# Rescheduling the row-maximum hand-off (transpose, PSUM copy, DMA into the packed queries) and the TensorE order within each steady-state step

A Trainium2 kernel in raw Bass, reviewed for correctness before it was run.

## The reference

~~~python
import numpy as np
import jax
import jax.numpy as jnp
def _softmax(x, axis=-1):
    return jax.nn.softmax(x, axis=axis)
def _gelu(x):
    return jax.nn.gelu(x, approximate=True)
def _silu(x):
    return jax.nn.silu(x)
def _sigmoid(x):
    return jax.nn.sigmoid(x)
def _layernorm(x, axis=-1, eps=1e-05):
    m = jnp.mean(x, axis=axis, keepdims=True)
    v = jnp.var(x, axis=axis, keepdims=True)
    return (x - m) / jnp.sqrt(v + eps)
def _scatter_add(tgt, idx, src, axis=0):
    return tgt.at[idx].add(src)
def _segment_sum(src, seg, n):
    return jax.ops.segment_sum(src, seg, n)
kernel_name = 'mk_xattn_seq_d1_seqx_r2_015b94'
def setup_inputs(seed: int=0):
    np.random.seed(seed)
    _w = jnp.asarray
    def _rec_inputs():
        import jax
        import jax.numpy as jnp
        _rk = jax.random.key(seed)
        x = -0.0001108 + 0.9999 * jax.random.normal(jax.random.fold_in(_rk, 1), (2, 2048, 640), jnp.float32)
        _lenS = 2048 - jax.random.randint(jax.random.fold_in(_rk, 7), (2,), 0, max(1, 2048 // 4) + 1, jnp.int32)
        _lenS2 = 77 - jax.random.randint(jax.random.fold_in(_rk, 8), (2,), 0, max(1, 77 // 4) + 1, jnp.int32)
        _ctx_2048P = jax.random.normal(jax.random.fold_in(_rk, 11), (2, 16, 1024), jnp.float32)
        _ctx_2048c = jax.random.dirichlet(jax.random.fold_in(_rk, 511), 0.3 * jnp.ones((16,), jnp.float32), (2, 77))
        _ctx_2048t = jnp.einsum('bsk,bkd->bsd', _ctx_2048c, _ctx_2048P)
        _ctx_2048t = _ctx_2048t * jax.lax.rsqrt(jnp.mean(jnp.square(_ctx_2048t)) + 1e-12) * 0.953939
        ctx_2048 = -0.000395056 + 1.00006 * (_ctx_2048t + 0.3 * jax.random.normal(jax.random.fold_in(_rk, 611), (2, 77, 1024), jnp.float32))
        return (x, ctx_2048)
    x, ctx_2048 = _rec_inputs()
    def _L0_xattn_setup():
        import jax, jax.numpy as jnp
        import numpy as np
        NUM_HEADS = 20
        TEXT_LEN = 77
        IP_SCALE = 1.0
        def _attend(q, k, v, sm_scale):
            scores = jnp.einsum('bhsd,bhld->bhsl', q, k) * sm_scale
            probs = jax.nn.softmax(scores, axis=-1)
            return jnp.einsum('bhsl,bhld->bhsd', probs, v)
        def _split_heads(x, h):
            b, s, c = x.shape
            return x.reshape(b, s, h, c // h).transpose(0, 2, 1, 3)
        def _merge_heads(x):
            b, h, s, d = x.shape
            return x.transpose(0, 2, 1, 3).reshape(b, s, h * d)
        key = jax.random.key(seed)
        ks = jax.random.split(key, 8)
        B, S, C, CC, L = (8, 2048, 640, 1024, TEXT_LEN + 4)
        sd_q = 1.0 / np.sqrt(C)
        sd_kv = 1.0 / np.sqrt(CC)
        return {'hidden_states': jax.random.normal(ks[0], (B, S, C), jnp.float32), 'encoder_hidden_states': jax.random.normal(ks[1], (B, L, CC), jnp.float32), 'Wq': jax.random.normal(ks[2], (C, C), jnp.float32) * sd_q, 'Wk': jax.random.normal(ks[3], (C, CC), jnp.float32) * sd_kv, 'Wv': jax.random.normal(ks[4], (C, CC), jnp.float32) * sd_kv, 'Wk_ip': jax.random.normal(ks[5], (C, CC), jnp.float32) * sd_kv, 'Wv_ip': jax.random.normal(ks[6], (C, CC), jnp.float32) * sd_kv, 'Wo': jax.random.normal(ks[7], (C, C), jnp.float32) * sd_q, 'bo': jnp.zeros((C,), jnp.float32)}
    _L0_xattn_all = _L0_xattn_setup()
    _L0_xattn_in = {k: v for k, v in _L0_xattn_all.items() if k in ('Wq', 'Wk', 'Wv', 'Wk_ip', 'Wv_ip', 'Wo', 'bo')}
    del _L0_xattn_all
    return {'x': x, 'ctx_2048': ctx_2048, 'L0_xattn_Wq': _L0_xattn_in['Wq'], 'L0_xattn_Wk': _L0_xattn_in['Wk'], 'L0_xattn_Wv': _L0_xattn_in['Wv'], 'L0_xattn_Wk_ip': _L0_xattn_in['Wk_ip'], 'L0_xattn_Wv_ip': _L0_xattn_in['Wv_ip'], 'L0_xattn_Wo': _L0_xattn_in['Wo'], 'L0_xattn_bo': _L0_xattn_in['bo']}
def reference(x, ctx_2048, L0_xattn_Wq, L0_xattn_Wk, L0_xattn_Wv, L0_xattn_Wk_ip, L0_xattn_Wv_ip, L0_xattn_Wo, L0_xattn_bo):
    import jax
    import jax.numpy as jnp
    def _L0_xattn_ref(hidden_states, encoder_hidden_states, Wq, Wk, Wv, Wk_ip, Wv_ip, Wo, bo):
        import jax, jax.numpy as jnp
        import numpy as np
        NUM_HEADS = 20
        TEXT_LEN = 77
        IP_SCALE = 1.0
        def _attend(q, k, v, sm_scale):
            scores = jnp.einsum('bhsd,bhld->bhsl', q, k) * sm_scale
            probs = jax.nn.softmax(scores, axis=-1)
            return jnp.einsum('bhsl,bhld->bhsd', probs, v)
        def _split_heads(x, h):
            b, s, c = x.shape
            return x.reshape(b, s, h, c // h).transpose(0, 2, 1, 3)
        def _merge_heads(x):
            b, h, s, d = x.shape
            return x.transpose(0, 2, 1, 3).reshape(b, s, h * d)
        residual = hidden_states
        B, S, C = hidden_states.shape
        H = NUM_HEADS
        D = C // H
        sm_scale = 1.0 / jnp.sqrt(jnp.asarray(D, hidden_states.dtype))
        text = encoder_hidden_states[:, :TEXT_LEN, :]
        ip = encoder_hidden_states[:, TEXT_LEN:, :]
        q = _split_heads(hidden_states @ Wq.T, H)
        k = _split_heads(text @ Wk.T, H)
        v = _split_heads(text @ Wv.T, H)
        out_text = _merge_heads(_attend(q, k, v, sm_scale))
        k_ip = _split_heads(ip @ Wk_ip.T, H)
        v_ip = _split_heads(ip @ Wv_ip.T, H)
        out_ip = _merge_heads(_attend(q, k_ip, v_ip, sm_scale))
        out = out_text + IP_SCALE * out_ip
        out = out @ Wo.T + bo
        return out + residual
    x = _L0_xattn_ref(x, ctx_2048, L0_xattn_Wq, L0_xattn_Wk, L0_xattn_Wv, L0_xattn_Wk_ip, L0_xattn_Wv_ip, L0_xattn_Wo, L0_xattn_bo)
    return x
_drawn_inputs = setup_inputs
def setup_inputs(seed=0):
    import zlib
    import numpy as np
    out = dict(_drawn_inputs(seed))
    spreads = {'L0_xattn_bo': (0.0, 0.1)}
    factors = {}
    for name, (base, spread) in spreads.items():
        noise = np.random.default_rng([zlib.crc32(name.encode()), seed]).standard_normal(out[name].shape)
        drawn = base * np.exp(spread * noise) if base else spread * noise
        out[name] = jnp.asarray(drawn.astype(out[name].dtype))
    for name, factor in factors.items():
        out[name] = (out[name] * factor).astype(out[name].dtype)
    return out
~~~

## The kernel before

This version passed the check below.

~~~python
import numpy as np
from contextlib import ExitStack
import concourse.bass as bass
from concourse import mybir
F32 = mybir.dt.float32
F32R = mybir.dt.float32r
F16 = mybir.dt.float16
ALU = mybir.AluOpType
ACT = mybir.ActivationFunctionType
AX_X = mybir.AxisListType.X
HEADS = 20
P = 128
TB = 512
def xattn_kernel(nc, x, ctx, wq, wk, wv, wo, bo, out):
    NB, _, G, _ = x.shape
    C = G * P
    HG = HEADS // G
    D = C // HEADS
    CC = ctx.shape[1]
    BL = ctx.shape[2]
    B = 2
    L = BL // B
    BPB = NB // B
    NU = NB * G
    TT = TB // P
    SCALE = float(D) ** -0.5
    TINY = 1e-30
    WARM_UP = 8
    RS = 3
    ROW_STEP = P // D
    def exists(t):
        return not isinstance(t, int) or 0 <= t < NB
    def shift(t, g, n):
        return t + (g + n) // G, (g + n) % G
    def nth(t, g):
        return t * G + g
    def slot_uses(t, g):
        return t * len(range(g % RS, G, RS)) + g // RS + 1
    def slot_before(t, g):
        back = next(n for n in range(1, 2 * G) if (g - n) % G % RS == g % RS)
        return shift(t, g, -back)
    def out_tiles(t, g):
        if isinstance(t, int):
            if (t, g) == (NB - 1, G - 2):
                return [(NB - 2, G - 3), (NB - 2, G - 2)]
            if (t, g) == (NB - 1, G - 1):
                return [(NB - 2, G - 1)]
            if t >= NB or (t, g) < (1, 1):
                return []
        return [(t - 1, g - 1) if g >= 1 else (t - 2, G - 1)]
    def filling(t, g):
        return isinstance(t, int) and t * G + g <= G
    def value_group(t, g):
        return (nth(t, g) + 1,) if isinstance(t, int) and -1 <= nth(t, g) < G - 1 else ()
    def query_group(t, g):
        return (nth(t, g) + 2,) if isinstance(t, int) and 0 <= nth(t, g) < G - 2 else ()
    def wo_chunks(t, g):
        return {0: (0, 1), G - 1: ()}.get(g, (g + 1,)) if isinstance(t, int) and t == 0 else ()
    def term_rows(term):
        return slice(1 + term, P, ROW_STEP)
    def is_last(t):
        return isinstance(t, int) and t == NB - 1
    def has_next(t):
        return not isinstance(t, int) or 0 <= t < NB - 1
    def x_split_at(t, g):
        return t + 1 if g == 2 and has_next(t) else None
    def wo_split_at(t, g):
        return {(0, 3): (0,), (0, 4): (1, 2), (1, 1): (3, 4)}.get((t, g), ()) if isinstance(t, int) else ()
    def attn_split_at(t, g):
        if isinstance(t, int) and (t, g) == (NB - 1, G - 1):
            return NB - 1, (0, 1, 2)
        if isinstance(t, int) and t == NB:
            return NB - 1, (3, 4) if g == 0 else ()
        return (t - 1, range(G)) if g == 0 and exists(t - 1) else (t, ())
    def run(engine, step, first, end):
        for g in (G - 2, G - 1):
            step(-1, g)
        for t in range(first):
            for g in range(G):
                step(t, g)
        with engine.Fori(first, end) as t:
            for g in range(G):
                step(t, g)
        for t in range(end, NB):
            for g in range(G):
                step(t, g)
        step(NB, 0)
    LOOP = (2, NB - 2)
    LOOP_PE = (BPB + 1, NB - 1)
    FIRST_DVE, FIRST_POOL = (0, 2), (1, 3, 4)
    LAST_DVE, LAST_POOL = (1, 3), (0, 2, 4)
    with ExitStack() as stack:
        def sb(name, shape, dt, into=stack):
            return into.enter_context(nc.sbuf_tensor(name, shape, dt))
        def sem(name):
            return stack.enter_context(nc.semaphore(name))
        def sems(name, n):
            return [sem(f"{name}{i}") for i in range(n)]
        wq_hi = sb("wq_hi", [P, G, C], F32R)
        with ExitStack() as start_up:
            wq_sb = sb("wq_sb", [P, G, C], F32, start_up)
        wq_lo = sb("wq_lo", [P, G, C], F32R)
        wo_hi = sb("wo_hi", [P, G, C], F32R)
        with ExitStack() as start_up:
            wo_sb = sb("wo_sb", [P, G, C], F32, start_up)
        wo_lo = sb("wo_lo", [P, G, C], F32R)
        k_packed = sb("k_packed", [P, HG, G, BL], F32R)
        head_mask = sb("head_mask", [P, HG], F32)
        k_diag = sb("k_diag", [P, G, B, HG * L], F32R)
        v_hi = sb("v_hi", [L, B, C], F16)
        v_lo = sb("v_lo", [L, B, C], F16)
        v_scale = sb("v_scale", [P, G], F32)
        v_inv = sb("v_inv", [P, G], F32)
        bias = sb("bias", [P, G], F32)
        ident = sb("ident", [P, P], F32)
        ones = sb("ones", [L, D], F16)
        x_f = sb("x_f", [P, G, TB], F32)
        x_hi = sb("x_hi", [P, G, TB], F32R)
        x_lo = sb("x_lo", [P, G, TB], F32R)
        q_hi = sb("q_hi", [P, RS, TB], F32R)
        q_lo = sb("q_lo", [P, RS, TB], F32R)
        q_packed = sb("q_packed", [P, RS, HG, TB], F32R)
        mx = sb("mx", [P, RS, HG, TT], F32)
        mxT = sb("mxT", [HG * TT, RS, P], F32R)
        with ExitStack() as start_up:
            wk_sb = sb("wk_sb", [P, CC, C], F32, start_up)
            k_hi = sb("k_hi", [P, G, BL], F32R, start_up)
            k_lo = sb("k_lo", [P, G, BL], F32R, start_up)
        p_f = sb("p_f", [L, HG, TB], F32)
        p_hi = sb("p_hi", [L, HG, TB], F16)
        p_lo = sb("p_lo", [L, HG, TB], F16)
        rden_t = sb("rden_t", [P, TB // D], F32)
        rden = sb("rden", [P, TB], F32)
        attn = sb("attn", [P, G, TB], F32)
        with ExitStack() as start_up:
            wv_sb = sb("wv_sb", [P, G, CC * P], F32, start_up)
            ctx_sb = sb("ctx_sb", [P, CC, BL], F32, start_up)
            vT = sb("vT", [P, BL], F32, start_up)
        attn_hi = sb("attn_hi", [P, G, TB], F32R)
        attn_lo = sb("attn_lo", [P, G, TB], F32R)
        x_res = sb("x_res", [P, RS, TB], F32)
        out_sb = sb("out_sb", [P, RS, TB], F32)
        def bank(name):
            return stack.enter_context(nc.psum_tensor(name, [P, 512], F32))
        ps_q, ps_o, ps_pv, ps_den = bank("ps_q"), bank("ps_o"), bank("ps_pv"), bank("ps_den")
        ps_s = [bank("ps_s0"), bank("ps_s1")]
        ps_m = [bank("ps_m0"), bank("ps_m1")]
        ps_mT = ps_m[0][0:HG * TT, 512 - P:512]
        ps_k = [ps_s[0], ps_s[1], ps_pv, ps_den, ps_o]
        ps_v, ps_vt = ps_o[:, 0:BL], ps_o[0:L, 512 - B * P:512]
        ps_last = [ps_q, ps_m[0], ps_m[1], ps_o, ps_s[0]]
        def out_bank(t, k):
            if is_last(t):
                return ps_last[k]
            return ps_q if isinstance(t, int) and (t, k) == (NB - 2, G - 2) else ps_o
        bias_in, ctx_in = sem("bias_in"), sems("ctx_in", CC // 2)
        wq_in, wo_in, x_in = sems("wq_in", G), sems("wo_in", G), sems("x_in", G)
        wk_in, wv_in = sems("wk_in", CC), sems("wv_in", G)
        kpack_in, q_cleared = sem("kpack_in"), sem("q_cleared")
        wq_hi_done, wq_lo_done = sem("wq_hi_done"), sem("wq_lo_done")
        wo_hi_done, wo_lo_done = sem("wo_hi_done"), sem("wo_lo_done")
        warm_ready = sem("warm_ready")
        zero_done, ident_done, mask_done, const_done = sem("zero_done"), sem("ident_done"), sem("mask_done"), sem("const_done")
        kproj_done, khi_done, klo_done, diag_done = sem("kproj_done"), sem("khi_done"), sem("klo_done"), sem("diag_done")
        vproj_done, vscale_done, vT_done = sem("vproj_done"), sem("vscale_done"), sem("vT_done")
        vtr_done, vhi_done, vlo_done = sem("vtr_done"), sem("vhi_done"), sem("vlo_done")
        xhi_done, xlo_dve, xlo_pool = sem("xhi_done"), sem("xlo_dve"), sem("xlo_pool")
        q_chunks, qhi_done, qlo_done = sem("q_chunks"), sem("qhi_done"), sem("qlo_done")
        pack_in = sems("pack_in", RS)
        PACK = 16 * (3 + 1)
        ms_done, max_done, mT_done, mT_copied = sem("ms_done"), sem("max_done"), sem("mT_done"), sem("mT_copied")
        s_done, pf_done, phi_done = sem("s_done"), sem("pf_done"), sem("phi_done")
        plo_done = sem("plo_done")
        pv_done, den_done, inv_done = sem("pv_done"), sem("den_done"), sem("inv_done")
        rden_done, norm_done = sem("rden_done"), sem("norm_done")
        ahi_done, alo_dve, alo_pool = sem("ahi_done"), sem("alo_dve"), sem("alo_pool")
        o_chunks, outs_done = sem("o_chunks"), sem("outs_done")
        res_in, out_in = sems("res_in", RS), sems("out_in", RS)
        last_done, last_in = sem("last_done"), sem("last_in")
        block = stack.enter_context(nc.Block())
        @block.sync
        def _(sp):
            def load_x(t, chunks):
                for c in chunks:
                    if exists(t - 1):
                        sp.wait_ge(q_chunks, G * nth(t - 1, 0) + c + 1)
                    sp.dma_start(x_f[:, c, :], x[t, :, c, :]).then_inc(x_in[c], 16)
            for c in range(CC):
                if c % 2 == 0:
                    sp.dma_start(ctx_sb[:, c:c + 2, :], ctx[:, c:c + 2, :]).then_inc(ctx_in[c // 2], 16)
                sp.dma_start(wk_sb[:, c, :], wk[:, c, :]).then_inc(wk_in[c], 16)
            def load_w(g):
                sp.dma_start(wq_sb[:, g, :], wq[:, g, :]).then_inc(wq_in[g], 16)
                if g == 0:
                    load_x(0, range(G))
                    sp.dma_start(bias[:, :], bo).then_inc(bias_in, 16)
                sp.dma_start(wv_sb[:, g, :], wv[:, g, :]).then_inc(wv_in[g], 16)
            load_w(0)
            load_w(1)
            sp.wait_ge(const_done, 1)
            sp.wait_ge(q_cleared, RS)
            for terms, src, done in (((0, 1), k_hi, khi_done), ((2,), k_lo, klo_done)):
                sp.wait_ge(done, G)
                for term in terms:
                    sp.dma_start(k_packed[term_rows(term), :, :, :].bitcast(F32),
                                 src[:, :, :].bitcast(F32)).then_inc(kpack_in, 16)
            load_w(2)
            def load_max(t, g):
                sp.wait_ge(mT_copied, nth(t, g) + 1)
                sp.dma_start(q_packed[0:1, g % RS, :, :].bitcast(F32).rearrange("o i (a c) -> o (i a) c", c=P),
                             mxT[:, g % RS, :].bitcast(F32)).then_inc(pack_in[g % RS], 16)
            def pack_q(t, g):
                for terms, src, done in (((2, 0), q_hi, qhi_done), ((1,), q_lo, qlo_done)):
                    sp.wait_ge(done, nth(t, g) + 1)
                    for term in terms:
                        sp.dma_start(q_packed[term_rows(term), g % RS, :, :].bitcast(F32),
                                     src[:, g % RS, :].bitcast(F32)).then_inc(pack_in[g % RS], 16)
            def step(t, g):
                if exists(shift(t, g, 1)[0]):
                    load_max(*shift(t, g, 1))
                if isinstance(t, int) and nth(t, g) in (-1, 0):
                    load_w(nth(t, g) + G - 1)
                xt = t + 2 if g == G - 1 else t + 1
                if exists(xt) and not (isinstance(xt, int) and xt == 0):
                    load_x(xt, {G - 1: (0, 1), 0: (2, 3), 1: (4,)}.get(g, ()))
                for c in wo_chunks(t, g):
                    sp.dma_start(wo_sb[:, c, :], wo[:, c, :]).then_inc(wo_in[c], 16)
                if exists(shift(t, g, 2)[0]):
                    pack_q(*shift(t, g, 2))
            run(sp, step, *LOOP)
        @block.gpsimd
        def _(pool):
            nc.gpsimd.memset(ident[:, :], 0.0).then_inc(zero_done, 1)
            pool.wait_ge(zero_done, 1)
            nc.gpsimd.affine_select(out=ident[:, :], in_=ident[:, :], compare_op=ALU.not_equal, fill=1.0,
                                    base=0, pattern=[[-1, P]], channel_multiplier=1).then_inc(ident_done, 1)
            pool.wait_ge(ident_done, 1)
            nc.gpsimd.memset(k_packed[:, :, :, :].bitcast(F32), -1.0).then_inc(const_done, 1)
            pool.wait_ge(const_done, 1)
            for i in range(RS):
                nc.gpsimd.memset(q_packed[:, i, :, :].bitcast(F32), 0.0).then_inc(q_cleared, 1)
            nc.gpsimd.memset(ones[:, :], 1.0).then_inc(const_done, 1)
            def x_low(t, chunks):
                for c in chunks:
                    pool.wait_ge(xhi_done, G * t + c + 1)
                    nc.gpsimd.tensor_tensor(x_lo[:, c, :], x_f[:, c, :], x_hi[:, c, :].bitcast(F32),
                                            ALU.subtract).then_inc(xlo_pool, 1)
            def p_low(t, g, i):
                pool.wait_ge(phi_done, HG * nth(t, g) + i + 1)
                pool.wait_ge(pf_done, HG * nth(t, g) + i + 1)
                if exists(shift(t, g, -1)[0]):
                    pool.wait_ge(pv_done, nth(t, g))
                nc.gpsimd.tensor_tensor(p_lo[:, i, :], p_f[:, i, :], p_hi[:, i, :],
                                        ALU.subtract).then_inc(plo_done, 1)
            def attn_low(t, chunks):
                for c in chunks:
                    pool.wait_ge(ahi_done, G * t + c + 1)
                    nc.gpsimd.tensor_tensor(attn_lo[:, c, :], attn[:, c, :], attn_hi[:, c, :].bitcast(F32),
                                            ALU.subtract).then_inc(alo_pool, 1)
            x_low(0, FIRST_POOL)
            def wq_low(c):
                pool.wait_ge(wq_hi_done, c + 1)
                pool.wait_ge(wq_lo_done, c)
                nc.gpsimd.tensor_tensor(wq_lo[:, c, :], wq_sb[:, c, :], wq_hi[:, c, :].bitcast(F32),
                                        ALU.subtract).then_inc(wq_lo_done, 1)
            wq_low(1)
            def wo_low(c):
                pool.wait_ge(wo_hi_done, c + 1)
                nc.gpsimd.tensor_tensor(wo_lo[:, c, :], wo_sb[:, c, :], wo_hi[:, c, :].bitcast(F32),
                                        ALU.subtract).then_inc(wo_lo_done, 1)
            def step(t, g):
                xt, (at, chunks) = x_split_at(t, g), attn_split_at(t, g)
                mine = [c for c in (LAST_POOL if is_last(at) else range(G)) if c in chunks]
                for c in query_group(t, g):
                    wq_low(c)
                if exists(t):
                    p_low(t, g, 0)
                    p_low(t, g, 1)
                attn_low(at, mine[:1])
                if exists(t):
                    p_low(t, g, 2)
                    p_low(t, g, 3)
                attn_low(at, mine[1:])
                if xt is not None:
                    x_low(xt, range(G))
                for c in wo_split_at(t, g):
                    wo_low(c)
            run(pool, step, *LOOP)
        @block.scalar
        def _(act):
            def x_high(t, chunks):
                for c in chunks:
                    act.wait_ge(x_in[c], 16 * (t + 1))
                    if exists(t - 1):
                        act.wait_ge(q_chunks, G * nth(t - 1, G - 1) + c + 1)
                    nc.scalar.copy(x_hi[:, c, :], x_f[:, c, :]).then_inc(xhi_done, 1)
            def start_k():
                for g in range(G):
                    act.wait_ge(kproj_done, g + 1)
                    nc.scalar.copy(k_hi[:, g, :], ps_k[g][:, 0:BL]).then_inc(khi_done, 1)
            def diagonal_k(b, heads):
                act.wait_ge(mask_done, 1)
                act.wait_ge(khi_done, G)
                for i in heads:
                    nc.scalar.mul(k_diag[:, :, b, L * i:L * (i + 1)],
                                  k_hi[:, :, L * b:L * (b + 1)].bitcast(F32),
                                  head_mask[:, i:i + 1]).then_inc(diag_done, 1)
            def w_high(w_in, w_sb, w_hi, done, chunks):
                for c in chunks:
                    act.wait_ge(w_in[c], 16)
                    nc.scalar.copy(w_hi[:, c, :], w_sb[:, c, :]).then_inc(done, 1)
            def v_high(g):
                act.wait_ge(vtr_done, B * (g + 1))
                nc.scalar.copy(v_hi[:, :, P * g:P * (g + 1)],
                               ps_vt.rearrange("l (b c) -> l b c", b=B)).then_inc(vhi_done, 1)
            def q_high(t, g):
                act.wait_ge(q_chunks, G * (nth(t, g) + 1))
                if exists(slot_before(t, g)[0]):
                    act.wait_ge(s_done, HG * (nth(*slot_before(t, g)) + 1))
                nc.scalar.copy(q_hi[:, g % RS, :], ps_q[:, :]).then_inc(qhi_done, 1)
            def attn_high(t, chunks):
                for c in chunks:
                    act.wait_ge(norm_done, G * t + c + 1)
                    if exists(t - 1):
                        act.wait_ge(o_chunks, G * nth(t - 1, G - 1) + c + 1)
                    nc.scalar.copy(attn_hi[:, c, :], attn[:, c, :]).then_inc(ahi_done, 1)
            def exponentials(t, g, i):
                act.wait_ge(s_done, HG * nth(t, g) + i + 1)
                if exists(shift(t, g, -1)[0]):
                    act.wait_ge(plo_done, HG * (nth(t, g) - 1) + i + 1)
                nc.scalar.activation(p_f[:, i, :], ps_s[i % 2][0:L, :], ACT.Exp,
                                     scale=SCALE).then_inc(pf_done, 1)
                if exists(shift(t, g, -1)[0]):
                    act.wait_ge(pv_done, nth(t, g))
                nc.scalar.activation(p_hi[:, i, :], ps_s[i % 2][0:L, :], ACT.Exp,
                                     scale=SCALE).then_inc(phi_done, 1)
            def copy_max(t, g):
                act.wait_ge(mT_done, nth(t, g) + 1)
                if exists(slot_before(t, g)[0]):
                    act.wait_ge(s_done, HG * (nth(*slot_before(t, g)) + 1))
                nc.scalar.copy(mxT[:, g % RS, :], ps_mT).then_inc(mT_copied, 1)
            def load_residual(t, k):
                if is_last(t):
                    return
                if exists(slot_before(t, k)[0]):
                    act.wait_ge(outs_done, nth(*slot_before(t, k)) + 1)
                act.dma_start(x_res[:, k % RS, :], x[t, :, k, :]).then_inc(res_in[k % RS], 16)
            def store(t, k):
                act.wait_ge(outs_done, nth(t, k) + 1)
                if is_last(t):
                    act.dma_start(out[t, k], x_f[:, k, :]).then_inc(last_in, 16)
                    return
                act.dma_start(out[t, k], out_sb[:, k % RS, :]).then_inc(out_in[k % RS], 16)
            w_high(wq_in, wq_sb, wq_hi, wq_hi_done, (0,))
            x_high(0, range(G))
            start_k()
            diagonal_k(0, range(HG))
            w_high(wq_in, wq_sb, wq_hi, wq_hi_done, (1,))
            def step(t, g):
                xt, (at, chunks) = x_split_at(t, g), attn_split_at(t, g)
                if exists(t):
                    exponentials(t, g, 0)
                    exponentials(t, g, 1)
                for tile in out_tiles(*shift(t, g, -1)):
                    store(*tile)
                attn_high(at, [c for c in (0, 1) if c in chunks])
                if exists(t):
                    exponentials(t, g, 2)
                for v in value_group(t, g) if exists(t) else ():
                    v_high(v)
                if exists(shift(t, g, 1)[0]):
                    copy_max(*shift(t, g, 1))
                for v in value_group(t, g) if not exists(t) else ():
                    v_high(v)
                if exists(t):
                    exponentials(t, g, 3)
                attn_high(at, [c for c in (2, 3) if c in chunks])
                for tile in out_tiles(*shift(t, g, 1)):
                    load_residual(*tile)
                attn_high(at, [c for c in (4,) if c in chunks])
                if xt is not None:
                    x_high(xt, range(0, 4))
                if exists(shift(t, g, 2)[0]):
                    q_high(*shift(t, g, 2))
                if xt is not None:
                    x_high(xt, (4,))
                w_high(wq_in, wq_sb, wq_hi, wq_hi_done, query_group(*shift(t, g, 1)))
                if isinstance(t, int) and t == 0 and g <= 1:
                    diagonal_k(1, range(HG // 2 * g, HG // 2 * (g + 1)))
                w_high(wo_in, wo_sb, wo_hi, wo_hi_done, wo_chunks(*shift(t, g, -1)))
            run(act, step, *LOOP)
            for k in range(G):
                store(NB - 1, k)
            for i in range(RS):
                act.wait_ge(out_in[i], 16 * (NB - 1) * len(range(i, G, RS)))
            act.wait_ge(last_in, 16 * G)
        @block.vector
        def _(dve):
            def start_k():
                for g in range(G):
                    dve.wait_ge(khi_done, g + 1)
                    nc.vector.tensor_tensor(k_lo[:, g, :], ps_k[g][:, 0:BL], k_hi[:, g, :].bitcast(F32),
                                            ALU.subtract).then_inc(klo_done, 1)
            def wq_low(chunks):
                for c in chunks:
                    dve.wait_ge(wq_hi_done, c + 1)
                    nc.vector.tensor_tensor(wq_lo[:, c, :], wq_sb[:, c, :],
                                            wq_hi[:, c, :].bitcast(F32), ALU.subtract).then_inc(wq_lo_done, 1)
            def scale_v(g):
                dve.wait_ge(vproj_done, g + 1)
                nc.vector.tensor_reduce(v_scale[:, g:g + 1], ps_v, AX_X, ALU.max,
                                        apply_absolute_value=True).then_inc(vscale_done, 1)
                dve.wait_ge(vscale_done, 3 * g + 1)
                nc.vector.tensor_scalar(v_scale[:, g:g + 1], v_scale[:, g:g + 1], TINY, None,
                                        ALU.max).then_inc(vscale_done, 1)
                dve.wait_ge(vscale_done, 3 * g + 2)
                nc.vector.reciprocal(v_inv[:, g:g + 1], v_scale[:, g:g + 1]).then_inc(vscale_done, 1)
                dve.wait_ge(vscale_done, 3 * g + 3)
                nc.vector.tensor_scalar(vT[:, :], ps_v, v_inv[:, g:g + 1], None, ALU.mult).then_inc(vT_done, 1)
            def v_low(g):
                dve.wait_ge(vhi_done, g + 1)
                nc.vector.tensor_tensor(v_lo[:, :, P * g:P * (g + 1)], ps_vt.rearrange("l (b c) -> l b c", b=B),
                                        v_hi[:, :, P * g:P * (g + 1)], ALU.subtract).then_inc(vlo_done, 1)
            def x_low(t, chunks):
                for c in chunks:
                    dve.wait_ge(xhi_done, G * t + c + 1)
                    nc.vector.tensor_tensor(x_lo[:, c, :], x_f[:, c, :], x_hi[:, c, :].bitcast(F32),
                                            ALU.subtract).then_inc(xlo_dve, 1)
            def q_low(t, g):
                dve.wait_ge(qhi_done, nth(t, g) + 1)
                nc.vector.tensor_tensor(q_lo[:, g % RS, :], ps_q[:, :], q_hi[:, g % RS, :].bitcast(F32),
                                        ALU.subtract).then_inc(qlo_done, 1)
            def reduce_max(t, g, tt):
                dve.wait_ge(ms_done, TT * nth(t, g) + tt + 1)
                if exists(slot_before(t, g)[0]):
                    dve.wait_ge(mT_done, nth(*slot_before(t, g)) + 1)
                nc.vector.tensor_reduce(mx[:, g % RS, :, tt],
                                        ps_m[tt % 2][:, 0:HG * L].rearrange("p (h k) -> p h k", k=L),
                                        AX_X, ALU.max).then_inc(max_done, 1)
            def invert_den(t, g):
                dve.wait_ge(pv_done, nth(t, g) + 1)
                nc.vector.transpose(rden[:, :], ps_den[:, :]).then_inc(den_done, 1)
                dve.wait_ge(den_done, nth(t, g) + 1)
                nc.vector.reciprocal(rden_t[:, :], rden[:, 0:TB:D]).then_inc(inv_done, 1)
                dve.wait_ge(inv_done, nth(t, g) + 1)
                nc.vector.transpose(rden[:, :], rden_t[:, :].unsqueeze(2).to_broadcast([P, TB // D, D])
                                    ).then_inc(rden_done, 1)
            def normalise(t, g):
                dve.wait_ge(rden_done, nth(t, g) + 1)
                if exists(t - 1):
                    dve.wait_ge(alo_pool, G * (t - 1) + g + 1)
                nc.vector.scalar_tensor_tensor(attn[:, g, :], ps_pv[:, :], v_scale[:, g:g + 1], rden[:, :],
                                               ALU.mult, ALU.mult).then_inc(norm_done, 1)
            def attn_low(t, c):
                dve.wait_ge(ahi_done, G * t + c + 1)
                nc.vector.tensor_tensor(attn_lo[:, c, :], attn[:, c, :], attn_hi[:, c, :].bitcast(F32),
                                        ALU.subtract).then_inc(alo_dve, 1)
            def finish_out(t, k):
                if is_last(t):
                    dve.wait_ge(last_done, k + 1)
                    nc.vector.scalar_tensor_tensor(x_f[:, k, :], out_bank(t, k)[:, :], bias[:, k:k + 1],
                                                   x_f[:, k, :], ALU.add, ALU.add).then_inc(outs_done, 1)
                    return
                dve.wait_ge(o_chunks, G * (nth(t, k) + 1))
                dve.wait_ge(res_in[k % RS], 16 * slot_uses(t, k))
                if exists(slot_before(t, k)[0]):
                    dve.wait_ge(out_in[k % RS], 16 * slot_uses(*slot_before(t, k)))
                nc.vector.scalar_tensor_tensor(out_sb[:, k % RS, :], out_bank(t, k)[:, :], bias[:, k:k + 1],
                                               x_res[:, k % RS, :], ALU.add, ALU.add).then_inc(outs_done, 1)
            nc.vector.memset(v_hi[:, 0, 0:TB], 1.0).then_inc(warm_ready, 1)
            dve.wait_ge(ident_done, 1)
            nc.vector.tensor_reduce(head_mask[:, :], ident[:, :].rearrange("p (d i) -> p i d", i=HG),
                                    AX_X, ALU.max).then_inc(mask_done, 1)
            wq_low((0,))
            x_low(0, FIRST_DVE)
            start_k()
            dve.wait_ge(bias_in, 16)
            def step(t, g):
                at, chunks = attn_split_at(t, g)
                last_t, last_g = shift(t, g, -1)
                if is_last(at) and 3 in chunks:
                    attn_low(at, 3)
                if exists(shift(t, g, 1)[0]):
                    reduce_max(*shift(t, g, 1), 0)
                    reduce_max(*shift(t, g, 1), 1)
                for v in value_group(t, g) if exists(t) else ():
                    scale_v(v)
                if exists(shift(t, g, 1)[0]):
                    reduce_max(*shift(t, g, 1), 2)
                    reduce_max(*shift(t, g, 1), 3)
                for v in value_group(t, g) if not exists(t) else ():
                    scale_v(v)
                for v in value_group(t, g):
                    v_low(v)
                if exists(last_t):
                    invert_den(last_t, last_g)
                    normalise(last_t, last_g)
                for tile in out_tiles(t, g):
                    finish_out(*tile)
                if is_last(at) and 1 in chunks:
                    attn_low(at, 1)
                if exists(shift(t, g, 2)[0]):
                    q_low(*shift(t, g, 2))
            run(dve, step, *LOOP)
            for k in range(G):
                finish_out(NB - 1, k)
        @block.tensor
        def _(pe):
            def warm_up():
                pe.wait_ge(warm_ready, 1)
                for _ in range(WARM_UP):
                    nc.tensor.matmul(ps_q[:, :], v_hi[:, 0, 0:P], v_hi[:, 0, 0:TB], start=True, stop=True)
            def start_k():
                for c in range(CC):
                    pe.wait_ge(ctx_in[c // 2], 16)
                    pe.wait_ge(wk_in[c], 16)
                    for g in range(G):
                        last = nc.tensor.matmul(ps_k[g][:, 0:BL], wk_sb[:, c, P * g:P * (g + 1)], ctx_sb[:, c, :],
                                                start=(c == 0), stop=(c == CC - 1))
                        if c == CC - 1:
                            last.then_inc(kproj_done, 1)
            def project_v(g, chunks):
                if g == 0:
                    pe.wait_ge(klo_done, G)
                else:
                    pe.wait_ge(vlo_done, g)
                pe.wait_ge(wv_in[g], 16)
                for c in chunks:
                    last = nc.tensor.matmul(ps_v, wv_sb[:, g, P * c:P * (c + 1)], ctx_sb[:, c, :],
                                            start=(c == 0), stop=(c == CC - 1))
                if CC - 1 in chunks:
                    last.then_inc(vproj_done, 1)
            def transpose_v(g):
                pe.wait_ge(ident_done, 1)
                pe.wait_ge(vT_done, g + 1)
                for b in range(B):
                    nc.tensor.transpose(ps_vt[:, P * b:P * (b + 1)], vT[:, L * b:L * (b + 1)],
                                        ident[:, :]).then_inc(vtr_done, 1)
            def project(ps, w_hi, w_lo, a_hi, a_lo, k, chunks, ready, done):
                for c in chunks:
                    ready(c)
                    for n, (w, a) in enumerate(((w_hi, a_hi), (w_lo, a_hi), (w_hi, a_lo))):
                        last = nc.tensor.matmul(ps[:, :], w[:, k, P * c:P * (c + 1)], a[:, c, :],
                                                start=(c == 0 and n == 0), stop=(c == G - 1 and n == 2))
                    last.then_inc(done, 1)
            def wait_x(t, c):
                pe.wait_ge(xhi_done, G * t + c + 1)
                if isinstance(t, int) and t == 0 and c in FIRST_DVE:
                    pe.wait_ge(xlo_dve, FIRST_DVE.index(c) + 1)
                elif isinstance(t, int) and t == 0:
                    pe.wait_ge(xlo_pool, FIRST_POOL.index(c) + 1)
                else:
                    pe.wait_ge(xlo_pool, G * t + c + 1 - len(FIRST_DVE))
            def wait_attn(t, c):
                pe.wait_ge(ahi_done, G * t + c + 1)
                if is_last(t) and c in LAST_DVE:
                    pe.wait_ge(alo_dve, LAST_DVE.index(c) + 1)
                elif is_last(t):
                    pe.wait_ge(alo_pool, G * t + LAST_POOL.index(c) + 1)
                else:
                    pe.wait_ge(alo_pool, G * t + c + 1)
            def project_q(t, g, chunks):
                def ready(c):
                    if isinstance(t, int) and t == 0 and c == 0:
                        pe.wait_ge(wq_hi_done, g + 1)
                        pe.wait_ge(wq_lo_done, g + 1)
                    if g == 0:
                        wait_x(t, c)
                if 0 in chunks and exists(shift(t, g, -1)[0]):
                    pe.wait_ge(qlo_done, nth(t, g))
                project(ps_q, wq_hi, wq_lo, x_hi, x_lo, g, chunks, ready, q_chunks)
            def max_scores(t, g, tt, b):
                if tt == 0:
                    pe.wait_ge(qhi_done, nth(t, g) + 1)
                if tt >= 2:
                    pe.wait_ge(max_done, TT * nth(t, g) + tt - 1)
                elif exists(shift(t, g, -1)[0]):
                    pe.wait_ge(max_done, TT * (nth(t, g) - 1) + tt + 3)
                    pe.wait_ge(mT_copied, nth(t, g))
                nc.tensor.matmul(ps_m[tt % 2][:, 0:HG * L], q_hi[:, g % RS, P * tt:P * (tt + 1)],
                                 k_diag[:, g, b, :], start=True, stop=True).then_inc(ms_done, 1)
            def transpose_max(t, g):
                pe.wait_ge(max_done, TT * (nth(t, g) + 1))
                nc.tensor.transpose(ps_mT, mx[:, g % RS, :, :].rearrange("p i t -> p (i t)"),
                                    ident[:, :]).then_inc(mT_done, 1)
            def scores(t, g, i, b):
                if i == 0:
                    pe.wait_ge(pack_in[g % RS], PACK * slot_uses(t, g))
                if i >= 2 or exists(shift(t, g, -1)[0]):
                    pe.wait_ge(phi_done, HG * nth(t, g) + i - 1)
                nc.tensor.matmul(ps_s[i % 2][0:L, :], k_packed[:, i, g, L * b:L * (b + 1)],
                                 q_packed[:, g % RS, i, :], start=True, stop=True).then_inc(s_done, 1)
            def values(t, g, b):
                def attend(v, p, **flags):
                    for i in range(HG):
                        nc.tensor.matmul(ps_pv[D * i:D * (i + 1), :], v[:, b, P * g + D * i:P * g + D * (i + 1)],
                                         p[:, i, :], tile_position=(0, D * i), **flags)
                def add_up(p, **flags):
                    for i in range(HG):
                        last = nc.tensor.matmul(ps_den[D * i:D * (i + 1), :], ones[:, :], p[:, i, :],
                                                tile_position=(0, D * i), **flags)
                    return last
                pe.wait_ge(phi_done, HG * (nth(t, g) + 1))
                if exists(shift(t, g, -1)[0]):
                    pe.wait_ge(norm_done, nth(t, g))
                attend(v_hi, p_hi, start=True, stop=False)
                attend(v_lo, p_hi, start=False, stop=False)
                add_up(p_hi, start=True, stop=False)
                pe.wait_ge(plo_done, HG * (nth(t, g) + 1))
                attend(v_hi, p_lo, start=False, stop=True)
                add_up(p_lo, start=False, stop=True).then_inc(pv_done, 1)
            def project_out(t, k, chunks):
                def ready(c):
                    if isinstance(t, int) and t == 0 and c == 0:
                        pe.wait_ge(wo_hi_done, k + 1)
                        pe.wait_ge(wo_lo_done, k + 1)
                    if k == 0:
                        wait_attn(t, c)
                if chunks[0] == 0 and out_bank(t, k) is ps_q:
                    pe.wait_ge(qlo_done, NU)
                elif chunks[0] == 0 and exists(shift(t, k, -1)[0]):
                    pe.wait_ge(outs_done, nth(t, k))
                project(out_bank(t, k), wo_hi, wo_lo, attn_hi, attn_lo, k, chunks, ready, o_chunks)
            def last_tiles(c):
                wait_attn(NB - 1, c)
                for k in range(G):
                    if c == 0 and k == 0:
                        pe.wait_ge(outs_done, nth(NB - 2, G - 1))
                    if c == 0 and k == 1:
                        pe.wait_ge(max_done, TT * NU)
                        pe.wait_ge(mT_copied, NU)
                    if c == 0 and k == 3:
                        pe.wait_ge(outs_done, nth(NB - 1, 0))
                    if c == 0 and k == 4:
                        pe.wait_ge(phi_done, HG * NU)
                    for n, (w, a) in enumerate(((wo_hi, attn_hi), (wo_lo, attn_hi), (wo_hi, attn_lo))):
                        last = nc.tensor.matmul(ps_last[k][:, :], w[:, k, P * c:P * (c + 1)], a[:, c, :],
                                                start=(c == 0 and n == 0), stop=(c == G - 1 and n == 2))
                    if c == G - 1:
                        last.then_inc(last_done, 1)
            warm_up()
            start_k()
            def batch(t):
                return t // BPB if isinstance(t, int) else B - 1
            def fill(t, g):
                max_t, max_g = shift(t, g, 1)
                last_t, last_g = shift(t, g, -1)
                query = shift(t, g, 2)
                if (t, g) == (-1, G - 2):
                    project_q(*query, range(G))
                    return
                if (t, g) == (-1, G - 1):
                    project_v(0, range(0, CC // 2))
                    pe.wait_ge(diag_done, HG)
                    max_scores(max_t, max_g, 0, batch(max_t))
                    max_scores(max_t, max_g, 1, batch(max_t))
                    project_v(0, range(CC // 2, CC))
                    max_scores(max_t, max_g, 2, batch(max_t))
                    max_scores(max_t, max_g, 3, batch(max_t))
                    project_q(*query, (0,))
                    transpose_max(max_t, max_g)
                    project_q(*query, (1,))
                    transpose_v(0)
                    project_q(*query, range(2, G))
                    return
                for v in value_group(t, g):
                    project_v(v, range(CC))
                if value_group(t, g):
                    max_scores(max_t, max_g, 0, batch(max_t))
                    max_scores(max_t, max_g, 1, batch(max_t))
                if (t, g) == (0, 0):
                    pe.wait_ge(kpack_in, 16 * 3)
                    pe.wait_ge(const_done, 2)
                if exists(t):
                    scores(t, g, 0, batch(t))
                    scores(t, g, 1, batch(t))
                if exists(last_t):
                    pe.wait_ge(vlo_done, nth(t, g))
                    values(last_t, last_g, batch(last_t))
                if not value_group(t, g):
                    max_scores(max_t, max_g, 0, batch(max_t))
                    max_scores(max_t, max_g, 1, batch(max_t))
                project_q(*query, (0,))
                max_scores(max_t, max_g, 2, batch(max_t))
                max_scores(max_t, max_g, 3, batch(max_t))
                scores(t, g, 2, batch(t))
                for v in value_group(t, g):
                    transpose_v(v)
                if not exists(last_t):
                    project_q(*query, (1,))
                scores(t, g, 3, batch(t))
                if exists(last_t):
                    project_q(*query, (1,))
                transpose_max(max_t, max_g)
                project_q(*query, range(2, G))
            def step(t, g):
                max_t, max_g = shift(t, g, 1)
                last_t, last_g = shift(t, g, -1)
                tiles = out_tiles(t, g)
                if filling(t, g):
                    fill(t, g)
                    return
                if isinstance(t, int) and (t, g) == (1, 1):
                    pe.wait_ge(diag_done, HG * B)
                values(last_t, last_g, batch(last_t))
                if exists(t):
                    scores(t, g, 0, batch(t))
                    scores(t, g, 1, batch(t))
                if exists(max_t):
                    max_scores(max_t, max_g, 0, batch(max_t))
                    max_scores(max_t, max_g, 1, batch(max_t))
                if tiles:
                    project_out(*tiles[0], (0, 1))
                if exists(max_t):
                    max_scores(max_t, max_g, 2, batch(max_t))
                    max_scores(max_t, max_g, 3, batch(max_t))
                if exists(t):
                    scores(t, g, 2, batch(t))
                if tiles:
                    project_out(*tiles[0], (2, 3))
                if exists(t):
                    scores(t, g, 3, batch(t))
                if exists(max_t):
                    transpose_max(max_t, max_g)
                if tiles:
                    project_out(*tiles[0], (4,))
                if exists(shift(t, g, 2)[0]):
                    project_q(*shift(t, g, 2), range(G))
                for tile in tiles[1:]:
                    project_out(*tile, range(G))
                if isinstance(t, int) and (t, g) == (NB - 1, G - 1):
                    last_tiles(0)
                if isinstance(t, int) and t == NB:
                    for c in range(1, G):
                        last_tiles(c)
            run(pe, step, *LOOP_PE)
def kernel(x, ctx_2048, L0_xattn_Wq, L0_xattn_Wk, L0_xattn_Wv, L0_xattn_Wk_ip, L0_xattn_Wv_ip, L0_xattn_Wo,
           L0_xattn_bo):
    import concourse.bacc as bacc
    from concourse.bass_utils import run_bass_kernel_spmd
    Bn, S, C = x.shape
    _, L, CC = ctx_2048.shape
    G = C // P
    NB = Bn * S // TB
    def w_layout(w):
        w = np.asarray(w)
        return np.ascontiguousarray(w.reshape(w.shape[0], -1, P).transpose(2, 1, 0))
    def heads_inside(w):
        w = np.asarray(w)
        return w.reshape(G, P * HEADS // C, C // HEADS, -1).transpose(0, 2, 1, 3).reshape(w.shape)
    def by_group(w):
        w = w_layout(w)
        return np.ascontiguousarray(w.reshape(P, -1, G, P).transpose(0, 2, 1, 3).reshape(P, G, -1))
    arrays = {
        "x": np.ascontiguousarray(np.asarray(x).reshape(NB, TB, G, P).transpose(0, 3, 2, 1)),
        "ctx": w_layout(np.asarray(ctx_2048).reshape(Bn * L, CC)),
        "wq": by_group(heads_inside(L0_xattn_Wq)),
        "wk": w_layout(heads_inside(L0_xattn_Wk)),
        "wv": by_group(L0_xattn_Wv),
        "wo": by_group(L0_xattn_Wo),
        "bo": np.ascontiguousarray(np.asarray(L0_xattn_bo).reshape(G, P).T),
    }
    nc = bacc.Bacc("TRN2", target_bir_lowering=False, num_devices=1)
    aps = [nc.dram_tensor(f"in_{n}", a.shape, mybir.dt.from_np(a.dtype), kind="ExternalInput").ap()
           for n, a in arrays.items()]
    out = nc.dram_tensor("out", (NB, G, P, TB), F32, kind="ExternalOutput").ap()
    xattn_kernel(nc, *aps, out)
    r = run_bass_kernel_spmd(nc, [{f"in_{n}": a for n, a in arrays.items()}], core_ids=[0])
    got = r.results[0]["out"]
    return got.transpose(0, 3, 1, 2).reshape(Bn, S, C)
~~~

## The change

In the steady state, the row maxima of a tile are to be transposed at the end of the previous step, then copied out of PSUM and loaded into `q_packed` at the start of the tile's own step. TensorE runs the next tile's maximum scores and part of the output projection before `scores`, so the copy and DMA are hidden behind matmuls. The query projection and second output tiles are split around `scores(t, g, 3)` to keep TensorE busy while the exponentials run. The filling steps keep the old order, with the hand-off done one step ahead.

~~~diff
--- before.py
+++ after.py
@@ -215,9 +215,11 @@
                     for term in terms:
                         sp.dma_start(q_packed[term_rows(term), g % RS, :, :].bitcast(F32),
                                      src[:, g % RS, :].bitcast(F32)).then_inc(pack_in[g % RS], 16)
             def step(t, g):
-                if exists(shift(t, g, 1)[0]):
+                if exists(t) and not filling(*shift(t, g, -1)):
+                    load_max(t, g)
+                if filling(t, g):
                     load_max(*shift(t, g, 1))
                 if isinstance(t, int) and nth(t, g) in (-1, 0):
                     load_w(nth(t, g) + G - 1)
                 xt = t + 2 if g == G - 1 else t + 1
@@ -357,8 +359,10 @@
             diagonal_k(0, range(HG))
             w_high(wq_in, wq_sb, wq_hi, wq_hi_done, (1,))
             def step(t, g):
                 xt, (at, chunks) = x_split_at(t, g), attn_split_at(t, g)
+                if exists(t) and not filling(*shift(t, g, -1)):
+                    copy_max(t, g)
                 if exists(t):
                     exponentials(t, g, 0)
                     exponentials(t, g, 1)
                 for tile in out_tiles(*shift(t, g, -1)):
@@ -367,9 +371,9 @@
                 if exists(t):
                     exponentials(t, g, 2)
                 for v in value_group(t, g) if exists(t) else ():
                     v_high(v)
-                if exists(shift(t, g, 1)[0]):
+                if filling(t, g):
                     copy_max(*shift(t, g, 1))
                 for v in value_group(t, g) if not exists(t) else ():
                     v_high(v)
                 if exists(t):
@@ -701,34 +705,39 @@
                     fill(t, g)
                     return
                 if isinstance(t, int) and (t, g) == (1, 1):
                     pe.wait_ge(diag_done, HG * B)
+                query = shift(t, g, 2)
                 values(last_t, last_g, batch(last_t))
-                if exists(t):
-                    scores(t, g, 0, batch(t))
-                    scores(t, g, 1, batch(t))
                 if exists(max_t):
                     max_scores(max_t, max_g, 0, batch(max_t))
                     max_scores(max_t, max_g, 1, batch(max_t))
                 if tiles:
                     project_out(*tiles[0], (0, 1))
                 if exists(max_t):
                     max_scores(max_t, max_g, 2, batch(max_t))
                     max_scores(max_t, max_g, 3, batch(max_t))
+                if tiles:
+                    project_out(*tiles[0], (2,))
+                if exists(t):
+                    scores(t, g, 0, batch(t))
+                    scores(t, g, 1, batch(t))
+                if tiles:
+                    project_out(*tiles[0], (3, 4))
                 if exists(t):
                     scores(t, g, 2, batch(t))
-                if tiles:
-                    project_out(*tiles[0], (2, 3))
+                if exists(query[0]):
+                    project_q(*query, (0,))
+                for tile in tiles[1:]:
+                    project_out(*tile, (0, 1))
                 if exists(t):
                     scores(t, g, 3, batch(t))
+                if exists(query[0]):
+                    project_q(*query, range(1, G))
+                for tile in tiles[1:]:
+                    project_out(*tile, range(2, G))
                 if exists(max_t):
                     transpose_max(max_t, max_g)
-                if tiles:
-                    project_out(*tiles[0], (4,))
-                if exists(shift(t, g, 2)[0]):
-                    project_q(*shift(t, g, 2), range(G))
-                for tile in tiles[1:]:
-                    project_out(*tile, range(G))
                 if isinstance(t, int) and (t, g) == (NB - 1, G - 1):
                     last_tiles(0)
                 if isinstance(t, int) and t == NB:
                     for c in range(1, G):
~~~

## The check

The check is the build for the chip, then a run in the instruction-level simulator with its race detector on. The run must end, and the outputs must be finite and agree with the reference within bounds. The ways it can end:

A. it passes
B. a data race: two accesses to the same memory (SBUF, PSUM or DRAM) that nothing orders, a PSUM bank conflict among them
C. a semaphore race: a wait that different increments can meet, or an increment or clear that is not ordered with a wait and can change what the wait sees
D. deadlock or hang: instructions wait on each other for ever, whether the build finds the cycle, the simulator stops, or the run times out
E. NaN or inf turns up in an output or on the way
F. wrong values: finite, but they differ from the reference by more than the check allows
G. a read of memory that was never written or still holds another tile's data, or an access out of bounds
H. the build refuses the kernel: no space, an operand or instruction that the hardware rules do not allow, or a check of the builder such as low-precision accumulation
I. the chip stops the program with an error

## The review, before the run

Sizes: NB = 8, G = 5, HG = 4, RS = 3, NU = 40. Write n = nth(t, g). `run` starts every engine at `step(-1, 3)` and `step(-1, 4)`, so n runs from -2.

**Least trusted: the new guard at n = -2.** `filling` is `t * G + g <= G` with no lower bound, so it is true for n = -2 to 5. The old guard was `exists(shift(t, g, 1)[0])`. At (-1, 3) the successor is (-1, 4), which does not exist, so nothing was emitted. The new `if filling(t, g):` has no `exists` test, so SP emits `load_max(-1, 4)` and ACT emits `copy_max(-1, 4)`.

- ACT: `act.wait_ge(mT_done, nth(t, g) + 1)` becomes a wait for 0. `slot_before(-1, 4)` is (-1, 1), so its wait is skipped too. The copy into `mxT[:, 1, :]` reads `ps_mT`, which is `ps_m[0][0:16, 384:512]`. No instruction has written that region. Warm-up uses `ps_q`, K uses the `ps_k` banks, and the first `transpose_max` comes in `fill(-1, 4)`. The simulator holds NaN there.
- SP: `sp.wait_ge(mT_copied, 0)` passes at once. The DMA reads `mxT[:, 1, :]` and writes `q_packed[0:1, 1]`. Nothing orders it with the ACT copy into the same `mxT` slot. Either the source was never written, or the two accesses race.

**Counts after that.**
- `mT_copied` runs one ahead. `load_max(0, 0)` waits for 1, which the stray copy supplies, so it may read `mxT[:, 0, :]` before it is written.
- `max_scores` for n = 1 waits for `mT_copied` 1, so TensorE may write bank `ps_m[0]` while ACT still reads `ps_mT`. That is a bank conflict.
- `pack_in[1]` gains 16. The first use of slot 1 waits for PACK = 64, but 16 + 16 + 48 = 80 will arrive, so the wait can pass with one DMA missing.

**Which comes first.** ACT's stray copy precedes `q_high(0, 0)` in program order, and `max_scores(0, 0, 0)` waits for `qhi_done` 1. The stray copy therefore does not collide with the first maximum scores. It always reads unwritten PSUM, and the SP DMA is issued at about the same time. The first complaint should be the unwritten read, unless it is reported as NaN or the detector reports the `mxT` pair first.

**Checked and sound elsewhere.**
- Step 5 to 7 hand-over: step 5 still handles tile 6. At step 6 the previous step is filling and step 6 is not, so neither branch runs. Step 7 handles tile 7. Each real tile is copied and loaded once.
- Symbolic loop trips: `filling` is false for a non-integer t, so only the new branch is emitted.
- Tail: `transpose_max` for tile 39 is in step 38 and its copy is in step 39. `step(8, 0)` emits neither.
- Steady-state cycle: `max_scores(n+1, 0)` needs `mT_copied` n+1, which comes from the start of ACT step n. That needs `mT_done` from the end of PE step n-1. No loop closes.
- `scores(n)` needs `load_max(n)` at the start of SP step n, and `pack_q(n)` from SP step n-2. Neither depends on a later TensorE instruction.
- ACT step n-1 finishes on `q_chunks` of tile n+1, which PE step n-1 produces.
- Interleaved projections: `project_q` in `ps_q` and `project_out` in `ps_o` keep one open group per bank. Chunk order stays 0 to 4, so the `q_chunks` and `o_chunks` counts hold.
- `tiles[1:]` at (7, 3) uses `ps_q` after `qlo_done` 40, and no query projection remains there.
- `scores` still waits for `phi_done` before reusing `ps_s`, and `values` still waits for `norm_done`.
- Shapes, dtypes, allocation and numerics are unchanged.

Chances: A 0.02, B 0.21, C 0.03, D 0.02, E 0.27, F 0.01, G 0.41, H 0.02, I 0.01.

Forecast: G

## The result

The version read memory that it had not written, or went out of bounds.

~~~text
RuntimeError: Attempt to read data for psum tensor ps_m0 (id: 7) accessed memory that's uninitialized
~~~

## The repair

A later version passed the same check. Against the failing version:

~~~diff
--- before.py
+++ after.py
@@ -218,7 +218,7 @@
             def step(t, g):
                 if exists(t) and not filling(*shift(t, g, -1)):
                     load_max(t, g)
-                if filling(t, g):
+                if filling(t, g) and exists(shift(t, g, 1)[0]):
                     load_max(*shift(t, g, 1))
                 if isinstance(t, int) and nth(t, g) in (-1, 0):
                     load_w(nth(t, g) + G - 1)
@@ -372,7 +372,7 @@
                     exponentials(t, g, 2)
                 for v in value_group(t, g) if exists(t) else ():
                     v_high(v)
-                if filling(t, g):
+                if filling(t, g) and exists(shift(t, g, 1)[0]):
                     copy_max(*shift(t, g, 1))
                 for v in value_group(t, g) if not exists(t) else ():
                     v_high(v)
~~~

## Which parts matter

Each of these was run through the same check:

- only the part of the repair at lines 221 to 221 (from `if filling(t, g):`) of the failing version: read memory that it had not written, or went out of bounds, as before
- only the part of the repair at lines 375 to 375 (from `if filling(t, g):`) of the failing version: read memory that it had not written, or went out of bounds ("RuntimeError: Attempt to read data for sbuf tensor mxT (id: 29) accessed memory that's uninitialized")

## Why

**The fault.** Two lines that now read `if filling(t, g):`, one in SP's `step` and one in ACT's, replaced `if exists(shift(t, g, 1)[0]):`. `filling` is `isinstance(t, int) and t * G + g <= G`, which has an upper bound and no lower one.

`run` starts every engine with `for g in (G - 2, G - 1): step(-1, g)`. With G = 5 the first step is (-1, 3), whose number is -2, so `filling` holds. Its successor `shift(-1, 3, 1)` is (-1, 4), which is not a tile. The old guard rejected it; the new one emits `copy_max(-1, 4)` on ACT and `load_max(-1, 4)` on SP. The next step, (-1, 4), has the real successor (0, 0) and needs its call.

**How the message arises.** In `copy_max(-1, 4)`, `nth` is -1, so `act.wait_ge(mT_done, nth(t, g) + 1)` waits for 0 and passes. `slot_before(-1, 4)` is (-1, 1), so the `s_done` wait is skipped. The copy then reads `ps_mT`, columns 384 to 511 of `ps_m0`.

Until `last_tiles` runs, only `transpose_max` writes that region. Its first call is in `fill(-1, 4)`, and it transposes row maxima of scores computed from `q_hi`. ACT writes the first `q_hi` in `q_high(0, 0)`, later in the same ACT step as the stray copy. The region is therefore unwritten at that read, whatever the timing, and the tool names `ps_m0`.

SP has the matching defect. `sp.wait_ge(mT_copied, nth(t, g) + 1)` also waits for 0, and the DMA reads `mxT[:, 1, :]`.

**The repair.** Both guards become `if filling(t, g) and exists(shift(t, g, 1)[0]):`. The part runs show that both are needed:
- With only the SP line repaired, the check fails as before; ACT still emits its copy.
- With only the ACT line repaired, the tool reports `mxT` as uninitialized; SP still loads a slot that nothing has written.

This is a cure and does not merely silence the check. The calls for a tile that does not exist are gone, and with them one extra increment of `mT_copied` and 16 extra counts on `pack_in[1]`, which could have let later waits pass early.

**Unrelated lines.** The first new branch, `if exists(t) and not filling(*shift(t, g, -1)):`, emits nothing at t = -1 because `exists(t)` is false. The reordered `scores`, `project_out`, `project_q` and `transpose_max` calls on TensorE are unchanged in the version that passes.

**Not settled.** No run shows what the extra increments would have done, because both messages printed come from the first stray accesses. The run with only the SP line has no message printed beyond its class.

## On a chip

Probably real harm, not run: by the PSUM page of the Trainium skill, PSUM keeps what earlier kernels in the process left and reads as zeros in a fresh process, so the stray copy would read stale data or zeros, and by the code it would leave `mT_copied` one ahead and `pack_in[1]` 16 ahead for good. `load_max` could then fetch a slot of `mxT` before its copy, and in the steady state `max_scores` could write bank `ps_m[0]` while ACT still reads `ps_mT`, which the same page describes as a collision error with wrong data.

## The review in hindsight

The review was right. The deciding step was to put n = -2 into the new guard: "`filling` is `t * G + g <= G` with no lower bound", followed by the finding that the wait becomes a wait for 0 and the copy reads a region "No instruction has written". It also named the SP load and its unwritten source, which the run with only the ACT line repaired confirmed.

One consequence was placed wrongly. It said "`max_scores` for n = 1 waits for `mT_copied` 1, so TensorE may write bank `ps_m[0]` while ACT still reads `ps_mT`." That call also has `pe.wait_ge(qhi_done, nth(t, g) + 1)`, here 2, and `q_high(0, 1)` follows `copy_max(0, 0)` in ACT's own step (-1, 4), so that pair stays ordered.

The hazard belongs to the steady state. There `copy_max(t, g)` opens step n, while `q_high` for tile n+1 was already issued in step n-1, so only `mT_copied` guards the bank against that copy. This did not affect the forecast.

## What to carry to other kernels

When a guard that tests whether a tile exists is replaced by one that tests the phase of a pipeline, evaluate the new guard at the first prologue step, negative indices included. A wait computed as index + 1 becomes a wait for 0 at index -1 and protects nothing. If the same guard is written on several engines, repair each one: here either line alone still failed the check.
